# Readiness rule of the list scheduler that orders the second block's work across the engines

A Trainium2 kernel in raw Bass, reviewed for correctness before it was run.

## The reference

~~~python
import numpy as np
import jax
import jax.numpy as jnp
def _softmax(x, axis=-1):
    return jax.nn.softmax(x, axis=axis)
def _gelu(x):
    return jax.nn.gelu(x, approximate=True)
def _silu(x):
    return jax.nn.silu(x)
def _sigmoid(x):
    return jax.nn.sigmoid(x)
def _layernorm(x, axis=-1, eps=1e-05):
    m = jnp.mean(x, axis=axis, keepdims=True)
    v = jnp.var(x, axis=axis, keepdims=True)
    return (x - m) / jnp.sqrt(v + eps)
def _scatter_add(tgt, idx, src, axis=0):
    return tgt.at[idx].add(src)
def _segment_sum(src, seg, n):
    return jax.ops.segment_sum(src, seg, n)
kernel_name = 'mk_xattn_ffn_d1_seqx_r4_f78b94'
def setup_inputs(seed: int=0):
    np.random.seed(seed)
    _w = jnp.asarray
    def _rec_inputs():
        import jax
        import jax.numpy as jnp
        _rk = jax.random.key(seed)
        x = 7.22e-05 + 1 * jax.random.normal(jax.random.fold_in(_rk, 1), (4, 512, 256), jnp.float32)
        _lenS = 512 - jax.random.randint(jax.random.fold_in(_rk, 7), (4,), 0, max(1, 512 // 4) + 1, jnp.int32)
        _lenS2 = 1024 - jax.random.randint(jax.random.fold_in(_rk, 8), (4,), 0, max(1, 1024 // 4) + 1, jnp.int32)
        _ctx_1024P = jax.random.normal(jax.random.fold_in(_rk, 11), (4, 16, 256), jnp.float32)
        _ctx_1024c = jax.random.dirichlet(jax.random.fold_in(_rk, 511), 0.3 * jnp.ones((16,), jnp.float32), (4, 1024))
        _ctx_1024t = jnp.einsum('bsk,bkd->bsd', _ctx_1024c, _ctx_1024P)
        _ctx_1024t = _ctx_1024t * jax.lax.rsqrt(jnp.mean(jnp.square(_ctx_1024t)) + 1e-12) * 0.953939
        ctx_1024 = 4.13588e-05 + 0.999923 * (_ctx_1024t + 0.3 * jax.random.normal(jax.random.fold_in(_rk, 611), (4, 1024, 256), jnp.float32))
        _validS = jnp.arange(512)[None, :] < _lenS[:, None]
        _validS2 = jnp.arange(1024)[None, :] < _lenS2[:, None]
        _causal = jnp.tril(jnp.ones((512, 512), dtype=bool))
        mask_BxS2_ik0 = jnp.where(jnp.broadcast_to(_validS2[:, :], (4, 1024)), 0, 1).astype(jnp.int32)
        return (x, ctx_1024, mask_BxS2_ik0)
    x, ctx_1024, mask_BxS2_ik0 = _rec_inputs()
    def _L0_xattn_setup():
        import jax, jax.numpy as jnp
        import numpy as np
        B, S, D, H = (4, 512, 256, 16)
        DK = D // H
        def _rope(x):
            s, d = (x.shape[-2], x.shape[-1])
            inv_freq = 1.0 / 10000.0 ** (jnp.arange(0, d, 2, dtype=jnp.float32) / d)
            angles = jnp.arange(s, dtype=jnp.float32)[:, None] * inv_freq[None, :]
            ang = jnp.repeat(angles, 2, axis=-1)
            cos, sin = (jnp.cos(ang), jnp.sin(ang))
            xp = x.reshape(*x.shape[:-1], d // 2, 2)
            rot = jnp.stack((-xp[..., 1], xp[..., 0]), axis=-1).reshape(x.shape)
            return x * cos + rot * sin
        key = jax.random.key(seed)
        ks = jax.random.split(key, 8)
        scale = 1.0 / np.sqrt(D)
        return {'q': jax.random.normal(ks[0], (B, S, D), dtype=jnp.float32), 'k': jax.random.normal(ks[1], (B, S, D), dtype=jnp.float32), 'v': jax.random.normal(ks[2], (B, S, D), dtype=jnp.float32), 'mask': jax.random.randint(ks[3], (B, S), 0, 2, dtype=jnp.int32), 'w_q': jax.random.normal(ks[4], (D, D), dtype=jnp.float32) * scale, 'w_k': jax.random.normal(ks[5], (D, D), dtype=jnp.float32) * scale, 'w_v': jax.random.normal(ks[6], (D, D), dtype=jnp.float32) * scale, 'w_o': jax.random.normal(ks[7], (D, D), dtype=jnp.float32) * scale}
    _L0_xattn_all = _L0_xattn_setup()
    _L0_xattn_in = {k: v for k, v in _L0_xattn_all.items() if k in ('w_q', 'w_k', 'w_v', 'w_o')}
    del _L0_xattn_all
    def _L0_ffn_setup():
        import jax, jax.numpy as jnp
        import numpy as np
        EPS = 1e-05
        NUM_HEADS = 16
        NUM_KV_HEADS = 4
        NUM_EXPERTS = 8
        TOP_K = 2
        def _layernorm(x, w, b):
            mu = jnp.mean(x, axis=-1, keepdims=True)
            var = jnp.mean((x - mu) ** 2, axis=-1, keepdims=True)
            return (x - mu) * jax.lax.rsqrt(var + EPS) * w + b
        key = jax.random.key(seed)
        ks = jax.random.split(key, 8)
        S, B, H = (256, 4, 256)
        F = 512
        hd = H // NUM_HEADS
        qkv_out = (NUM_HEADS + 2 * NUM_KV_HEADS) * hd
        w_scale = 0.02
        return {'hidden_states': jax.random.normal(ks[0], (S, B, H), jnp.float32), 'ln1_weight': jnp.ones((H,), jnp.float32), 'ln1_bias': jnp.zeros((H,), jnp.float32), 'ln2_weight': jnp.ones((H,), jnp.float32), 'ln2_bias': jnp.zeros((H,), jnp.float32), 'qkv_weight': jax.random.normal(ks[1], (qkv_out, H), jnp.float32) * w_scale, 'proj_weight': jax.random.normal(ks[2], (H, H), jnp.float32) * w_scale, 'router_weight': jax.random.normal(ks[3], (NUM_EXPERTS, H), jnp.float32) * w_scale, 'moe_w1': jax.random.normal(ks[4], (NUM_EXPERTS, H, F), jnp.float32) * w_scale, 'moe_w2': jax.random.normal(ks[5], (NUM_EXPERTS, F, H), jnp.float32) * w_scale}
    _L0_ffn_all = _L0_ffn_setup()
    _L0_ffn_in = {k: v for k, v in _L0_ffn_all.items() if k in ('ln1_weight', 'ln1_bias', 'ln2_weight', 'ln2_bias', 'qkv_weight', 'proj_weight', 'router_weight', 'moe_w1', 'moe_w2')}
    del _L0_ffn_all
    return {'x': x, 'ctx_1024': ctx_1024, 'mask_BxS2_ik0': mask_BxS2_ik0, 'L0_xattn_w_q': _L0_xattn_in['w_q'], 'L0_xattn_w_k': _L0_xattn_in['w_k'], 'L0_xattn_w_v': _L0_xattn_in['w_v'], 'L0_xattn_w_o': _L0_xattn_in['w_o'], 'L0_ffn_ln1_weight': _L0_ffn_in['ln1_weight'], 'L0_ffn_ln1_bias': _L0_ffn_in['ln1_bias'], 'L0_ffn_ln2_weight': _L0_ffn_in['ln2_weight'], 'L0_ffn_ln2_bias': _L0_ffn_in['ln2_bias'], 'L0_ffn_qkv_weight': _L0_ffn_in['qkv_weight'], 'L0_ffn_proj_weight': _L0_ffn_in['proj_weight'], 'L0_ffn_router_weight': _L0_ffn_in['router_weight'], 'L0_ffn_moe_w1': _L0_ffn_in['moe_w1'], 'L0_ffn_moe_w2': _L0_ffn_in['moe_w2']}
def reference(x, ctx_1024, mask_BxS2_ik0, L0_xattn_w_q, L0_xattn_w_k, L0_xattn_w_v, L0_xattn_w_o, L0_ffn_ln1_weight, L0_ffn_ln1_bias, L0_ffn_ln2_weight, L0_ffn_ln2_bias, L0_ffn_qkv_weight, L0_ffn_proj_weight, L0_ffn_router_weight, L0_ffn_moe_w1, L0_ffn_moe_w2):
    import jax
    import jax.numpy as jnp
    def _L0_xattn_ref(q, k, v, mask, w_q, w_k, w_v, w_o):
        import jax, jax.numpy as jnp
        import numpy as np
        B, S, D, H = (4, 512, 256, 16)
        DK = D // H
        def _rope(x):
            s, d = (x.shape[-2], x.shape[-1])
            inv_freq = 1.0 / 10000.0 ** (jnp.arange(0, d, 2, dtype=jnp.float32) / d)
            angles = jnp.arange(s, dtype=jnp.float32)[:, None] * inv_freq[None, :]
            ang = jnp.repeat(angles, 2, axis=-1)
            cos, sin = (jnp.cos(ang), jnp.sin(ang))
            xp = x.reshape(*x.shape[:-1], d // 2, 2)
            rot = jnp.stack((-xp[..., 1], xp[..., 0]), axis=-1).reshape(x.shape)
            return x * cos + rot * sin
        def split_heads(x):
            b, s, _ = x.shape
            return x.reshape(b, s, H, DK).transpose(0, 2, 1, 3)
        query = split_heads(q @ w_q.T)
        key_ = split_heads(k @ w_k.T)
        value = split_heads(v @ w_v.T)
        query = _rope(query)
        key_ = _rope(key_)
        scores = jnp.einsum('bhqd,bhkd->bhqk', query, key_) / np.sqrt(DK)
        scores = jnp.where(mask[:, None, None, :] == 0, -10000.0, scores)
        attn = jax.nn.softmax(scores, axis=-1)
        x = jnp.einsum('bhqk,bhkd->bhqd', attn, value)
        x = x.transpose(0, 2, 1, 3).reshape(q.shape[0], -1, H * DK)
        return x @ w_o.T
    def _L0_ffn_ref(hidden_states, ln1_weight, ln1_bias, ln2_weight, ln2_bias, qkv_weight, proj_weight, router_weight, moe_w1, moe_w2):
        import jax, jax.numpy as jnp
        import numpy as np
        EPS = 1e-05
        NUM_HEADS = 16
        NUM_KV_HEADS = 4
        NUM_EXPERTS = 8
        TOP_K = 2
        def _layernorm(x, w, b):
            mu = jnp.mean(x, axis=-1, keepdims=True)
            var = jnp.mean((x - mu) ** 2, axis=-1, keepdims=True)
            return (x - mu) * jax.lax.rsqrt(var + EPS) * w + b
        S, B, H = hidden_states.shape
        hd = H // NUM_HEADS
        rep = NUM_HEADS // NUM_KV_HEADS
        scale = 1.0 / hd ** 0.5
        ln1_out = _layernorm(hidden_states, ln1_weight, ln1_bias)
        qkv = jnp.einsum('sbh,oh->sbo', ln1_out, qkv_weight)
        q = qkv[..., :NUM_HEADS * hd].reshape(S, B, NUM_HEADS, hd)
        k = qkv[..., NUM_HEADS * hd:(NUM_HEADS + NUM_KV_HEADS) * hd].reshape(S, B, NUM_KV_HEADS, hd)
        v = qkv[..., (NUM_HEADS + NUM_KV_HEADS) * hd:].reshape(S, B, NUM_KV_HEADS, hd)
        k = jnp.repeat(k, rep, axis=2)
        v = jnp.repeat(v, rep, axis=2)
        scores = jnp.einsum('sbhd,tbhd->bhst', q, k) * scale
        causal = jnp.tril(jnp.ones((S, S), bool))
        scores = jnp.where(causal, scores, jnp.finfo(scores.dtype).min)
        probs = jax.nn.softmax(scores, axis=-1)
        attn = jnp.einsum('bhst,tbhd->sbhd', probs, v).reshape(S, B, H)
        proj_out = jnp.einsum('sbh,oh->sbo', attn, proj_weight)
        hidden_after_attn = hidden_states + proj_out
        ln2_out = _layernorm(hidden_after_attn, ln2_weight, ln2_bias)
        x = ln2_out.reshape(-1, H)
        logits = jnp.einsum('th,eh->te', x, router_weight)
        gate = jax.nn.softmax(logits, axis=-1)
        top_probs, top_idx = jax.lax.top_k(gate, TOP_K)
        h_mid = jax.nn.gelu(jnp.einsum('th,ehf->etf', x, moe_w1))
        expert_out = jnp.einsum('etf,efh->eth', h_mid, moe_w2)
        e_ids = jnp.arange(NUM_EXPERTS)[:, None, None]
        weights = jnp.sum(jnp.where(top_idx[None] == e_ids, top_probs[None], 0.0), axis=-1)
        moe_out = jnp.einsum('eth,et->th', expert_out, weights).reshape(S, B, H)
        return hidden_after_attn + moe_out
    x = x + _L0_xattn_ref(_layernorm(x, axis=-1), ctx_1024, ctx_1024, mask_BxS2_ik0, L0_xattn_w_q, L0_xattn_w_k, L0_xattn_w_v, L0_xattn_w_o)
    x = x + _L0_ffn_ref(_layernorm(x, axis=-1), L0_ffn_ln1_weight, L0_ffn_ln1_bias, L0_ffn_ln2_weight, L0_ffn_ln2_bias, L0_ffn_qkv_weight, L0_ffn_proj_weight, L0_ffn_router_weight, L0_ffn_moe_w1, L0_ffn_moe_w2)
    return x
_drawn_inputs = setup_inputs
def setup_inputs(seed=0):
    import zlib
    import numpy as np
    out = dict(_drawn_inputs(seed))
    spreads = {'L0_ffn_ln1_weight': (1.0, 0.6),
     'L0_ffn_ln1_bias': (0.0, 0.8),
     'L0_ffn_ln2_weight': (1.0, 0.6),
     'L0_ffn_ln2_bias': (0.0, 0.8)}
    factors = {'L0_ffn_router_weight': 6.762, 'L0_ffn_moe_w1': 6.035, 'L0_ffn_moe_w2': 5.846}
    for name, (base, spread) in spreads.items():
        noise = np.random.default_rng([zlib.crc32(name.encode()), seed]).standard_normal(out[name].shape)
        drawn = base * np.exp(spread * noise) if base else spread * noise
        out[name] = jnp.asarray(drawn.astype(out[name].dtype))
    for name, factor in factors.items():
        out[name] = (out[name] * factor).astype(out[name].dtype)
    return out
~~~

## The kernel before

This version passed the check below.

Parts that the change does not touch are left out, as marked.

~~~python
import numpy as np
import collections
import concourse.bass as bass
from concourse import mybir
from contextlib import ExitStack
F32 = mybir.dt.float32
F32R = mybir.dt.float32r
BF16 = mybir.dt.bfloat16
I32 = mybir.dt.int32
U32 = mybir.dt.uint32
ALU = mybir.AluOpType
ACT = mybir.ActivationFunctionType
AX = mybir.AxisListType
P = 128
B, SQ, SK, D = 4, 512, 1024, 256
H, DK = 16, 16
KC = D // P
QT, KT = SQ // P, SK // P
NT = B * QT
EPS = 1e-5
MASKED = -10000.0
PAIRS = 4
UNITS = 2 * B
QUADS = 2 * UNITS
GROUPS = QUADS * KT
R_MASK = 3 * DK
R_MAX = R_MASK + 1
R_ALL = R_MAX + 2
HALF = 64
def lead(quad):
    return 3 + 0.25 * max(quad - 5, 0)
GROUP_COST = 2.3
JOB_COST = {"q": 1.4, "k": 1.4, "v": 1.4, "oP": 1.4, "xT": 1.0, "oT": 1.0, "out": 0.5}
def attention_order():
# ... lines 35 to 63 left out
    for quad in range(1, QUADS):
        first, last = when(max(8 * (quad - 1) - lead(quad - 1), 0)), when(8 * quad - lead(quad))
        todo = maxes(quad)
        timed += [(place(first + (last - first) * n / (len(todo) - 1)), j) for n, j in enumerate(todo[:-1])] + [(place(last) + 0.6, todo[-1])]
    timed.sort(key=lambda x: x[0])
    late = 1 + max(int(t) for t, j in timed if j[0] in ("max", "nm", "mxt"))
    def steps_of(g):
# ... lines 71 to 74 left out
        first, later = rest[:1], rest[1:]
        early = tops[:1] if len(tops) > 2 else []
        tops = tops[len(early):]
        steps = [("score", 4 * g)] + [("job", j) for j in early + first] + [("score", 4 * g + 1)] + [("job", j) for j in tops[:1]] + [("score", 4 * g + 2)]
        steps += [("weigh", g - 1)] * (g > 0) + [("score", 4 * g + 3)]
        for n in range(max(len(tops) - 1, len(later))):
            steps += [("job", j) for j in tops[1 + n:2 + n] + later[n:n + 1]]
        return steps
# ... lines 83 to 86 left out
    index = {j: n for n, j in enumerate(order)}
    assert len(index) == len(order)
    for b in range(1, B):
        assert index[("xT", b)] < index[("out", 4 * (b - 1))]
        assert b < 2 or index[("oT", b - 2)] < index[("xn", b)] and index[("oP", b - 2, 1)] < index[("xT", b)]
        assert index[("q", b, 1)] < index.get(("oT", b - 1), len(order))
        assert all(index[("v", b - 1, g, 1)] < index[("c", b, g)] for g in range(2))
    return order, index, before, steps, after
WARM = {GROUPS: 3, GROUPS + 1: 3, GROUPS + 2: 8}
FILL = 684
FILL_AT = range(5, 62)
def cross_attention(nc, ctx, io, xt, wide, narrow, values, ident, mv1, rates, split_dram, list_dram):
    order, index, before, group_steps, after = attention_order()
    def sb(name, shape, dt=F32):
        return ctx.enter_context(nc.sbuf_tensor(name, shape, dt))
    def sem(name):
        return ctx.enter_context(nc.semaphore(name))
# ... lines 104 to 129 left out
    NP = 8
# ... lines 131 to 140 left out
    q_dram = nc.dram_tensor("q_pieces", [B, 3, 2, P, SQ], F32, kind="Internal").ap()
    k_dram = nc.dram_tensor("k_pieces", [B, R_MAX, H, SK], F32, kind="Internal").ap()
# ... lines 143 to 159 left out
    BY_DVE = {("rope", 0, 2), ("rope", 0, 0)}
# ... lines 161 to 164 left out
    def on_act(j):
        return j[0] in ("w", "xT", "v", "mxt", "oT", "oT0", "oT1", "root0") or (j[0] in ("q", "k") and not turned_by_dve(j))
    def lo_by_pool(j):
        return j[0] == "c" and j[1] > 0 or j in (("w", "v"), ("w", "o"))
    def on_dve(j):
        return j[0] in ("xn", "xT", "max", "nm", "out", "oT", "oT0", "oT1", "oP", "oP1", "moments", "tile0", "again0", "rates0") or j in (("c", 0, 0), ("c", 0, 1)) or j in BY_DVE or (j[0] in ("q", "k") and turned_by_dve(j)) or (j[0] == "w" and not lo_by_pool(j))
    def on_pool(j):
        return lo_by_pool(j) or (j[0] == "rope" and j not in BY_DVE)
    def counted(mine):
        n, out = 0, {}
# ... lines 175 to 183 left out
    for now in group_steps:
        ring += [("score", j) if what == "score" else j for what, j in now if what == "score" or what in ("begin", "job") and in_ring(j)]
    ring_no = {j: n for n, j in enumerate(ring)}
    wide_slot, wide_before, held = {}, {}, None
    for j in order:
        if j[0] == "pair" or on_pe(j) and not in_ring(j):
            if j[0] == "oP1":
                wide_slot[j], wide_before[j] = held, None
                continue
            n = len(wide_slot) % 2 if held is None else 1 - held
            wide_slot[j] = n
            wide_before[j] = next((i for i in reversed(list(wide_slot)[:-1]) if wide_slot[i] == n), None)
# ... lines 196 to 213 left out
    def emptied(j):
        if j[0] == "score":
            return exp_done, j[1] + 1
        if j[0] == "pair":
            return exp_done, 4 * j[1] + 2
        return by_act(j) if in_ring(j) and not (j[0] in ("q", "k") and turned_by_dve(j)) else by_dve(j)
    def slot_emptied(j):
        if in_ring(j):
            return emptied(ring[ring_no[j] - 3]) if ring_no[j] >= 3 else None
        return emptied(wide_before[j]) if wide_before[j] and wide_before[j][0] != "warm" else None
    def score_bank(n):
        return wide[wide_slot["pair", n // 4]][:, n % 4, :] if ("pair", n // 4) in wide_slot and n % 4 < 2 else narrow[ring_no["score", n] % 3][:, :]
    def last_before(j, kinds):
        return next((i for i in reversed(order[:index[j]]) if i[0] in kinds), None)
# ... lines 228 to 234 left out
    def set_before(j):
        return in_sets[in_sets.index(j) - 2] if j in in_sets[2:] else None
    c_blocks = [(j[1], j[2]) for j in order if j[0] == "c" and j[1:] != (0, 0)]
    k_blocks = [j for j in blocks if j[2] < 2]
    def kept(j):
# ... lines 240 to 243 left out
    def _(sp):
# ... lines 245 to 268 left out
        def landed(u, heads):
            return quad_in if u == 0 and heads.start == 0 else stack_in[u % 3]
        def freed(u):
            if u >= 3:
# ... lines 273 to 358 left out
    def turn(engine, step, settle, b, part):
# ... lines 360 to 362 left out
        cos, sin = (tab[:, part % 2, n, :].unsqueeze(1).to_broadcast([P, 2, 512]) for n in range(2))
        if part < 2 and not taken:
            n = k_blocks.index(("rope", b, part))
            step(engine.tensor_scalar(keep[n % 2][:, :], keep[n % 2][:, :].bitcast(I32), 0.0, 0.0, ALU.is_equal, ALU.is_equal))
            settle()
            step(engine.tensor_tensor(a[:, :, :], a[:, :, :], keep[n % 2][:, :].unsqueeze(1).to_broadcast([P, 2, 512]), ALU.mult))
            settle()
        if part < 2 or not taken:
            step(engine.tensor_tensor(z[:, :, :], a[:, :, :], cos, ALU.mult))
            settle()
# ... lines 373 to 383 left out
    def _(pool):
# ... lines 385 to 400 left out
        for j in order:
            if not on_pool(j):
                continue
            if j[0] == "c":
# ... lines 405 to 433 left out
        fetch(1)
        for n in range(len(pieces)):
            _, chunks, cols, dst = pieces[n]
            raw, hi = (t[n % 3][:, :, :].rearrange("p a b -> p (a b)")[:, 0:chunks * cols] for t in (raws, his))
# ... lines 438 to 443 left out
            pool.dma_start(dst[1], raw).then_inc(split_out[n % 3], 16)
            if n + 2 < len(pieces):
                fetch(n + 2)
        for i in range(3):
            pool.wait_ge(split_out[i], 32 * len(range(i, len(pieces), 3)))
    @block.scalar
    def _(act):
# ... lines 451 to 461 left out
        def job(j):
            kind = j[0]
            if kind == "rate":
                tiles = slice(0, QT) if j[1] == 0 else slice(QT, NT)
                act.wait_ge(var_set, j[1] + 1)
                nc.scalar.activation(std[:, tiles], varc[:, tiles], ACT.Sqrt).then_inc(std_set, 1)
            if not on_act(j):
                return
            if kind == "root0":
# ... lines 471 to 479 left out
            if kind in ("xT", "oT", "oT0", "oT1"):
                before_it = last_before(j, ("q", "oP"))
                if before_it is not None:
                    act.wait_ge(*by_pe(before_it))
                dst, src = xT_hi[:, turned(j), :], slot[:, turned(j), :]
# ... lines 485 to 522 left out
        for g, now in enumerate(group_steps):
            if g in FILL_AT:
                fill(FILL_AT.index(g))
            for what, j in now:
                if what == "score":
                    exponential(j)
                elif what == "weigh" and j % 8 == 7:
                    take_out(j // 8)
                elif what == "job" and j[0] == "pair":
                    exponential(4 * g)
                    exponential(4 * g + 1)
# ... lines 534 to 537 left out
        for j in after:
            job(j)
        act.wait_ge(filled, 16 * len(FILL_AT))
    @block.vector
    def _(dve):
# ... lines 543 to 566 left out
        for j in order:
# ... lines 568 to 571 left out
            if kind == "mask":
                masks()
                continue
            if not on_dve(j):
                continue
            if on_pe(j):
# ... lines 578 to 644 left out
            elif kind == "out":
                b, first = j[1] // 4, 64 * (j[1] % 4)
                if b > 0 and first == 0:
                    dve.wait_ge(*by_pe(("oT", b - 1)))
                if first == 0 and b + 1 < B:
                    dve.wait_ge(*by_pe(("xT", b + 1)))
                if j[1] > 0:
# ... lines 652 to 693 left out
    def _(pe):
        pe.wait_ge(ident_in, 16)
        def product(out, left, right, part=None):
            passes = [(a, c, k) for a, c in ((0, 0), (0, 1), (1, 0)) for k in range(KC)]
            for n, (a, c, k) in enumerate(passes):
                if part is None or n // KC in part:
                    last = nc.tensor.matmul(out, left(a, k), right(c, k), start=n == 0, stop=n == len(passes) - 1)
            return last
        def weight(w, cols=slice(0, D)):
# ... lines 703 to 707 left out
        def project_inputs(j):
            kind = j[0]
            if kind == "q" and j[2] == 0:
                pe.wait_ge(*by_dve(("xT", j[1])))
                pe.wait_ge(*by_splitter(("w", "q")))
            elif kind == "k" and j[3] == 0:
                pe.wait_ge(*by_splitter(("c", j[1], j[2])))
                pe.wait_ge(*by_splitter(("w", "k")))
            elif kind == "v" and j[1:] == (0, 0, 0):
                pe.wait_ge(*by_splitter(("w", "v")))
            elif kind == "oP":
# ... lines 719 to 755 left out
        def job(j):
            if j[0] == "pair":
                pair(j[1])
            if not on_pe(j):
                return
            kind = j[0]
# ... lines 762 to 772 left out
            elif kind == "max":
                quad, hp, qt, kh = j[1:]
                u, h = quad // 2, 2 * (quad % 2) + hp
                if (quad, hp, qt, kh) == (0, 0, 0, 0):
                    pe.wait_ge(quad_in, 96)
                if (hp, qt, kh) == (0, 0, 0) and (quad % 2 == 0 and quad > 0 or quad == 1):
                    pe.wait_ge(stack_in[u % 3], 64 * (u // 3 + 1))
                for i in (1, 0):
# ... lines 781 to 791 left out
            elif kind == "out":
                pe.wait_ge(outT_set, j[1] + 1)
                for qt in range(QT):
                    last = nc.tensor.transpose(slot[:, 0, P * qt:P * qt + P], outT[:, P * qt:P * qt + P], ident[:, :])
            elif kind in ("oP0", "oP1"):
                project_inputs(j)
                k = int(kind[2])
                for t in range(QT) if k == 0 else range(2 * j[2], 2 * j[2] + 2):
                    for n, (a, c) in enumerate(((0, 0), (0, 1), (1, 0))):
                        last = nc.tensor.matmul(slot[:, t // 2, D * (t % 2):D * (t % 2) + D], (xT_hi, xT_lo)[a][:, k, P * t:P * t + P], (w_hi, w_lo)[c]["o"][:, k, :],
                                                start=(k, n, t % 2) == (0, 0, 0), stop=(k, n, t % 2) == (1, 2, 1))
            elif kind in ("oT", "oT0", "oT1"):
                pe.wait_ge(*by_dve(("out", 4 * j[1] + (1 if kind == "oT0" else 3))))
                for k in range(KC)[turned(j)]:
                    for t in range(QT):
                        last = nc.tensor.transpose(slot[:, k, P * t:P * t + P], attn[:, t, P * k:P * k + P], ident[:, :])
            last.then_inc(pe_done, 1)
        def score(n):
            g, hq = divmod(n, 4)
            u, quad, kt = g // 16, g // 8, g % 8
            h, r = 2 * (quad % 2) + hq // 2, HALF * (hq % 2)
            if kt == 0 and hq == 0:
                pe.wait_ge(maxrow_in[quad % 2], 32 * (quad // 2 + 1))
            if ("score", n) in ring_no and slot_emptied(("score", n)):
                pe.wait_ge(*slot_emptied(("score", n)))
            nc.tensor.matmul(score_bank(n), kst[u % 3][r:r + R_ALL, h, P * kt:P * kt + P],
                             qst[u % 3][r:r + R_ALL, h, :], start=True, stop=True).then_inc(score_ready, 1)
        def weigh(g):
            b, kt = g // 32, g % 8
            pe.wait_ge(exp_done, 4 * g + 4)
            if g == 0:
                pe.wait_ge(values_prepared, 3)
            if g % 32 == 0:
                pe.wait_ge(*by_act(("v", b, 1, 1)))
            if kt == 0 and g > 0:
                pe.wait_ge(outT_set, g // 8)
            for hq in range(4):
                h = 4 * (g // 8 % 4) + hq
                last = nc.tensor.matmul(values[32 * hq:32 * hq + DK + 1, :], vaug[b % 2][:, kt, h, :], probs[:, (4 * g + hq) % NP, :],
                                        start=kt == 0, stop=kt == KT - 1)
            last.then_inc(pv_done, 1)
        for j in before:
            job(j)
        for now in group_steps:
            for what, j in now:
                if what == "score":
                    score(j)
                elif what == "weigh":
                    weigh(j)
                elif what == "begin":
                    begin(j)
                elif what == "finish":
                    finish(j)
                else:
                    job(j)
        weigh(GROUPS - 1)
        for j in after:
            job(j)
E_, F, EH = 8, 512, 4
FC = F // P
REP = H // EH
QKV = D + 2 * EH * DK
LEAST = -3.4028234663852886e38
TOKENS = B * SQ
TILES = 2 * TOKENS // P + E_ - 1
ROWS = (E_ - 1) * TOKENS + TILES * P
WIDE = D + 2
FAR = 1 << 24
EAGER = 0
def second_block_order():
    work = {"moments": ("DVE", 1.8), "firstd": ("DVE", 0.7), "root": ("ACT", 0.9), "again": ("DVE", 0.8), "rates": ("DVE", 0.8), "first": ("ACT", 2.1), "T": ("PE", 0.6), "Thi": ("ACT", 1.4),
            "Tlo": ("DVE", 0.7), "qkv": ("PE", 1.2), "qkvout": ("ACT", 0.5), "score": ("DVE", 0.0, 1.5, 2.0, 2.5), "top": ("DVE", 0.95), "exps": ("ACT", 0.9), "shares": ("DVE", 1.45), "v0": ("ACT", 0.42),
            "mix": ("DVE", 0.0, 0.7, 1.0, 1.25), "ao": ("PE", 0.4, 0.8, 1.2, 1.6), "Ahi": ("ACT", 0.55), "Alo": ("DVE", 0.7), "keep": ("ACT", 2.1), "proj": ("PE", 0.9), "hadd": ("DVE", 0.7), "res": ("POOL", 1.4),
            "stats": ("DVE", 2.7), "rn": ("DVE", 0.45), "n2": ("ACT", 2.1), "twin": ("ACT", 1.05), "ids": ("DVE", 0.2), "T2": ("PE", 0.6), "full2": ("ACT", 0.8), "router": ("PE", 1.3),
            "gates": ("DVE", 2.7), "rexp": ("ACT", 0.9), "rank": ("PE", 0.8), "place": ("DVE", 1.8), "scatter": ("POOL", 10.3)}
    needs = {("firstd", 0): [], ("moments", 0): [], ("root", 0, 0): [("moments", 0)], ("again", 0): [("root", 0, 0)], ("root", 0, 1): [("again", 0)], ("rates", 0): [("root", 0, 1)]}
    def add(item, *after):
        needs[item] = [i for i in after if i[1] >= 0]
    for j in range(QT):
        add(("first", j), ("rates", 0 if j > 0 else -1), ("T", j - 1, KC - 1))
        add(("keep", j), ("rates", 0 if j > 0 else -1), ("res", j - 2), ("n2", j - 2), ("qkvout", j, B - 1))
        for k in range(KC):
            add(("T", j, k), ("first", j), ("firstd", j if j == 0 else -1), ("Thi", j - 1, k) if j < 2 else ("Thi", j, 0) if k else ("Thi", j - 1, KC - 1))
            add(("Thi", j, k), ("T", j, k), ("qkv", j - 1, B - 1), ("Tlo", j - 1, k))
            add(("Tlo", j, k), ("Thi", j, k))
            add(("Ahi", j, k), ("ao", j, B - 1), ("proj", j - 1, B - 1))
            add(("Alo", j, k), ("Ahi", j, k))
            add(("T2", j, k), ("n2", j), (("Thi", j, 1) if j == QT - 1 else ("full2", j, 0)) if k else ("full2", j - 1, KC - 1) if j > 0 else ("Thi", 1, 1))
            add(("full2", j, k), ("T2", j, k), ("router", j - 1))
        for s in range(B):
            add(("qkv", j, s), ("Tlo", j, KC - 1), ("qkvout", j - (s < 2), (s + 2) % B))
            add(("qkvout", j, s), ("qkv", j, s), ("mix", j - 2, B - 1), ("v0", j - 2))
            if s > 0:
                add(("score", j, s), ("qkvout", j, s), ("qkvout", j, s - 1), ("ao", j - 1, s))
                add(("mix", j, s), ("shares", j), ("mix", j, s - 1) if s > 1 else ("mix", -1, s))
            add(("ao", j, s), ("mix", j, s) if s > 0 else ("v0", j), ("Alo", j - 1, KC - 1))
            add(("proj", j, s), ("Alo", j, KC - 1), ("hadd", j, 0) if s > 1 else ("hadd", j - 1, 1))
        for half in range(2):
            add(("hadd", j, half), ("proj", j, 2 * half + 1), ("keep", j))
        add(("v0", j), ("qkvout", j, 0), ("ao", j - 1, 0))
        add(("top", j), *(("score", j, s) for s in range(1, B)))
        add(("exps", j), ("top", j))
        add(("shares", j), ("exps", j))
        add(("res", j), ("hadd", j, 1), ("hadd", j, 0))
        add(("stats", j), ("hadd", j, 1), ("hadd", j, 0), ("rn", j - 1))
        add(("root", j, 2), ("stats", j))
        add(("rn", j), ("root", j, 2), ("n2", j - 1))
        add(("n2", j), ("rn", j), ("scatter", j - 2))
        add(("twin", j), ("n2", j))
        add(("ids", j), ("scatter", j - 2))
        add(("router", j), ("full2", j, 0), ("full2", j, KC - 1), ("place", j - 1))
        add(("gates", j), ("router", j), ("place", j - 1))
        add(("rexp", j), ("gates", j))
        add(("rank", j), ("gates", j))
        add(("place", j), ("rank", j), ("rexp", j), ("ids", j))
        add(("scatter", j), ("place", j), ("twin", j), ("scatter", j - 1))
    def cost_of(i):
        costs = work[i[0]][1:]
        return costs[i[2]] if len(costs) > 1 else costs[0]
    users = collections.defaultdict(list)
    for i in needs:
        for n in needs[i]:
            users[n].append(i)
    to_end = {}
    while len(to_end) < len(needs):
        for i in needs:
            if all(u in to_end for u in users[i]):
                to_end[i] = cost_of(i) + max([to_end[u] + 0.25 for u in users[i]], default=0)
    free, ended, order = collections.Counter(), {}, []
    while len(ended) < len(needs):
        ready = [i for i in needs if i not in ended and all(n in ended for n in needs[i])]
        def begin(i):
            return max([free[work[i[0]][0]]] + [ended[n] + 0.25 for n in needs[i]])
        item = min(ready, key=lambda i: begin(i) - EAGER * to_end[i])
        engine, cost = work[item[0]][0], cost_of(item)
        free[engine] = ended[item] = begin(item) + cost
        order.append((begin_of(ended, item, cost), item))
    return [item for _, item in sorted(order, key=lambda x: x[0])]
def begin_of(ended, item, cost):
    return ended[item] - cost
def second_block(nc, ctx, io, xt, wide, narrow, values, w1, w2, split_dram, ident, lncol, mv1, rates, list_dram, out, table, keep, far, y_first, y_in):
    order = second_block_order()
    index = {item: n for n, item in enumerate(order)}
    (w1_hi, w1_lo), (w2_hi, w2_lo) = w1, w2
    def sb(name, shape, dt=F32):
        return ctx.enter_context(nc.sbuf_tensor(name, shape, dt))
    def sem(name):
        return ctx.enter_context(nc.semaphore(name))
    router, tiny = sb("router", [P, KC, E_]), sb("tiny2", [P, 3 * QT + 2])
    qkvw_hi = w2_hi[:, E_ - 1, :, :].rearrange("p f d -> p (f d)")[:, 0:KC * QKV].rearrange("p (k n) -> p k n", k=KC)
    qkvw_lo = w2_lo[:, E_ - 1, :, :].rearrange("p f d -> p (f d)")[:, 0:KC * QKV].rearrange("p (k n) -> p k n", k=KC)
    projw_hi, projw_lo = w2_hi[:, E_ - 2, 0:KC, :], w2_lo[:, E_ - 2, 0:KC, :]
    below, every = sb("below", [P, P], BF16), sb("every", [P, P], BF16)
    iota = sb("iota", [P, E_])
    steps39, upto = sb("steps39", [P, TILES]), sb("upto", [P, E_, E_])
    lane, turns = sb("lane", [P, 1]), sb("turns", [P, TILES])
    var1, std1 = sb("var1", [P, QT - 1, B]), sb("std1", [P, QT - 1, B])
    rate1, rate2, shift1, shift2 = rates
    stats = sb("stats2", [P, B, 6])
    mv = sb("mv2", [P, B, 2])
    varc, std, rstd, shift = (sb(n, [P, B]) for n in ("varc2", "std2", "rstd2", "shift2c"))
    hs = [sb(f"h{i}", [P, B, D]) for i in range(2)]
    norm = sb("norm", [P, B, D])
    lists = [sb(f"lists{i}", [P, 2, B, WIDE]) for i in range(2)]
    full, full2 = sb("full", [P, KC, 512]), sb("full2", [P, KC, 512])
    yT_hi, yT_lo = w1_hi[:, E_ - 2, :, :], w1_lo[:, E_ - 2, :, :]
    aT_hi, aT_lo = w1_hi[:, E_ - 1, :, :], w1_lo[:, E_ - 1, :, :]
    qkvs = [sb(f"qkv{i}", [P, B, QKV]) for i in range(2)]
    SLOT = (0, 1, 3, 6)
    prod = sb("prod", [P, 10, D])
    stats1 = sb("stats1", [P, QT, 6])
    sc, share = sb("sc", [P, B, B, H]), sb("share", [P, B - 1, B, H])
    top, den = sb("top", [P, B - 1, H]), sb("den", [P, B - 1, H])
    logits = sb("logits", [P, B, E_ + 2])
    inv, gsum = sb("inv", [P, B]), sb("gsum", [P, B])
    best = sb("best", [P, B, 8])
    which = sb("which", [P, B, 8], U32)
    chosen, both = sb("chosen", [P, 2, B, E_]), sb("both", [P, B, E_], BF16)
    base = [sb(f"base{i}", [P, E_]) for i in range(2)]
    pos, posf = sb("pos", [P, B, E_]), sb("posf", [P, 2, B])
    rows_to = sb("rows_to", [P, QT, 2, B], U32)
    tokid = sb("tokid", [P, QT, 2, B], U32)
    many = sb("many", [P, E_])
    tiles_i, tiles_f, ends = sb("tiles_i", [P, E_], I32), sb("tiles_f", [P, E_]), sb("ends", [P, E_])
    before, farther, shorter = (prod[:, i:i + 2, :].rearrange("p s d -> p (s d)")[:, 0:TILES * (E_ - 1)].rearrange("p (n e) -> p n e", e=E_ - 1) for i in (0, 2, 4))
    stride, fewer = sb("stride", [P, E_ - 1]), sb("fewer", [P, E_ - 1])
    found, past = prod[:, 6, 0:3 * TILES].rearrange("p (r n) -> p r n", r=3), prod[:, 7, 0:TILES]
    T_bank, T2_bank = narrow[0:2]
    qkv_banks = [wide[0][:, i, 0:QKV] for i in range(2)]
    ao_banks = [wide[1][:, i, :] for i in range(2)]
    proj_bank = narrow[2]
    router_bank, rank_bank, total_bank = values[:, 0:B * E_], values[:, B * E_:2 * B * E_], values[:, 2 * B * E_:2 * B * E_ + E_]
    xv = xt[:, :, :].rearrange("p (s t) d -> p s t d", s=B)
    pe_done, act_done, dve_done = sem("pe_done2"), sem("act_done2"), sem("dve_done2")
    dve_step = sem("dve_step2")
    first_in, const_in, router_in, small_in = sem("lncol_in"), sem("const_in2"), sem("router_in"), [sem("wqkv_in"), sem("wproj_in")]
    expert_in, x_out = sem("expert_in"), sem("x_out")
    sum_out = [sem(f"sum_out{j}") for j in range(QT)]
    scattered = [sem(f"scattered{j}") for j in range(QT)]
    table_set = sem("table_set")
    ON_PE = ("T", "qkv", "ao", "proj", "T2", "router", "rank")
    ON_ACT = ("root", "first", "Thi", "qkvout", "exps", "v0", "Ahi", "keep", "n2", "twin", "full2", "rexp")
    ON_DVE = ("moments", "again", "rates", "Tlo", "score", "top", "shares", "mix", "Alo", "hadd", "stats", "rn", "gates", "place", "ids", "firstd")
    def counted(kinds):
        n, out = 0, {}
        for item in order:
            if item[0] in kinds:
                n += 1
                out[item] = n
        return out
    pe_no, act_no, dve_no = counted(ON_PE), counted(ON_ACT), counted(ON_DVE)
    def by_pe(*item):
        return pe_done, pe_no[item]
    def by_act(*item):
        return act_done, act_no[item]
    def by_dve(*item):
        return dve_done, dve_no[item]
    def group_rows(j, tokens, a):
        return qkvs[j % 2][:, tokens, a:a + EH * DK].unsqueeze(2)
    def keys(j, s):
        return group_rows(j, slice(0, s + 1), D).to_broadcast([P, s + 1, REP, EH * DK])
    def values_of(j, tokens):
        return group_rows(j, tokens, D + EH * DK)
    def first_bank(j, k):
        return T2_bank if j < 2 and k == 1 else T_bank
    def turned_bank(j, k):
        return T_bank if (j, k) == (QT - 1, 1) else T2_bank
    def by_turn(a):
        return a.rearrange("p t (r e) -> p t r e", r=REP)
    block = ctx.enter_context(nc.Block())
    @block.sync
    def _(sp):
        def load_expert(e):
            for i, (hi, lo) in enumerate((w1, w2)):
                for n, dst in enumerate((hi, lo)):
                    sp.dma_start(dst[:, e, :, :].rearrange("p k n -> p (k n)").bitcast(F32), split_dram[("w1", "w2")[i]][e][n]).then_inc(expert_in, 16)
        sp.dma_start(lncol[:, :, :], io["lncol"]).then_inc(first_in, 16)
        for i, (name, hi, lo) in enumerate((("wqkv", qkvw_hi, qkvw_lo), ("wproj", projw_hi, projw_lo))):
            for n, dst in enumerate((hi, lo)):
                sp.dma_start(dst[:, :, :].rearrange("p k n -> p (k n)").bitcast(F32), split_dram[name][n]).then_inc(small_in[i], 16)
        for tile, name in ((iota, "iota"), (base[0], "region"), (below.bitcast(mybir.dt.uint16), "below"), (every.bitcast(mybir.dt.uint16), "every"), (steps39, "steps39"), (lane, "lane"), (turns, "turns")):
            sp.dma_start(tile[:, :], io[name]).then_inc(const_in, 16)
        sp.dma_start(tokid[:, :, :, :], io["tokid"]).then_inc(const_in, 16)
        sp.dma_start(upto[:, :, :], io["upto"]).then_inc(const_in, 16)
        sp.dma_start(router[:, :, :], io["router"].rearrange("(k p) n -> p k n", p=P)).then_inc(router_in, 16)
        sum_rows = out.rearrange("(s t p) d -> t p s d", s=B, p=P)
        for j in range(QT):
            sp.dma_start(sum_rows[j], xv[:, :, j, :]).then_inc(x_out, 16)
        for e in range(E_ - 2):
            load_expert(e)
        sp.wait_ge(*by_pe("proj", QT - 1, B - 1))
        for e in range(E_ - 2, E_):
            load_expert(e)
        sp.wait_ge(expert_in, 64 * E_)
        sp.wait_ge(table_set, 2)
        starts = [sp.value_load(table[0:1, 1, n:n + 1], min_val=0, max_val=ROWS - P) for n in range(EARLY)]
        for j in range(QT):
            sp.wait_ge(scattered[j], 16 * 8)
        for n in range(EARLY):
            sp.dma_start(y_first[:, n, :].bitcast(U32), list_dram[bass.ds(starts[n], P), :]).then_inc(y_in[n], 16)
        for j in range(QT):
# ... lines 1053 to 1072 left out
    def _(act):
        tabled = [item for item in order if item[0] in ("root", "exps", "rexp")]
        def load_table_for_next(item):
            if tabled.index(item) + 1 < len(tabled):
                comes = tabled[tabled.index(item) + 1][0]
                if (comes == "root") != (item[0] == "root"):
                    nc.scalar.activation(tiny[:, tabled.index(item):tabled.index(item) + 1], ident[:, 0:1], ACT.Sqrt if comes == "root" else ACT.Exp)
        for item in order:
            kind = item[0]
            if kind == "root":
                j, r = item[1:]
                act.wait_ge(*by_dve(("moments", "again", "stats")[r], j))
# ... lines 1085 to 1163 left out
    def _(dve):
# ... lines 1165 to 1179 left out
        for item in order:
            kind = item[0]
            if kind not in ON_DVE:
                continue
            if own > 0:
# ... lines 1185 to 1197 left out
            elif kind == "again":
                dve.wait_ge(*by_act("root", item[1], 0))
                step(nc.vector.reciprocal(rate1[:, 1:, :], std1[:, :, :]))
                settle()
# ... lines 1202 to 1206 left out
            elif kind == "rates":
                dve.wait_ge(*by_act("root", item[1], 1))
                step(nc.vector.reciprocal(rate2[:, 1:, :], std1[:, :, :]))
                step(nc.vector.scalar_tensor_tensor(out=shift1[:, 1:, :], in0=mv1[:, 1:, :, 0], scalar=-1.0, in1=rate1[:, 1:, :], op0=ALU.mult, op1=ALU.mult))
# ... lines 1211 to 1263 left out
            elif kind == "rn":
                j = item[1]
                dve.wait_ge(*by_act("root", j, 2))
                if j > 0:
                    dve.wait_ge(*by_act("n2", j - 1))
# ... lines 1269 to 1359 left out
    def _(pe):
# ... lines 1361 to 1370 left out
        for item in order:
            kind = item[0]
            if kind not in ON_PE:
                continue
            j = item[1]
            if kind in ("T", "T2"):
                k = item[2]
                bank = first_bank(j, k) if kind == "T" else turned_bank(j, k)
                if kind == "T2" and (j, k) == (QT - 1, 1):
                    pe.wait_ge(*by_act("Thi", j, 1))
                elif kind == "T2" and (j, k) == (0, 0):
                    pe.wait_ge(*by_act("Thi", 1, 1))
                elif kind == "T" and j < 2:
                    if j > 0:
                        pe.wait_ge(*by_act("Thi", j - 1, k))
# ... lines 1386 to 1388 left out
                pe.wait_ge(*by_act("first" if kind == "T" else "n2", j))
                if kind == "T" and j == 0:
                    pe.wait_ge(*by_dve("firstd", 0))
                for s in range(B):
# ... lines 1393 to 1441 left out
EARLY = 2
WARM_END, WARM_LANDED, WARM_FIRST = 45, 12, 8
WARM = {("T", 0, 0): 22, ("qkv", 0, 0): 10, ("qkv", 1, 0): 8}
SLOTS = 8
LANES = 4
PIECES = 6
def experts_block(nc, ctx, wide, narrow, values, w1, w2, ident, lncol, list_dram, out, table, keep, far, y_first, y_in):
    (w1_hi, w1_lo), (w2_hi, w2_lo) = w1, w2
    def sb(name, shape, dt=F32):
        return ctx.enter_context(nc.sbuf_tensor(name, shape, dt))
    def sem(name):
        return ctx.enter_context(nc.semaphore(name))
# ... lines 1454 to 1608 left out
def tables():
# ... lines 1610 to 1618 left out
    return {"tab": np.ascontiguousarray(turn), "ident": np.eye(P, dtype=np.float32), "iota": np.tile(experts, (P, 1)),
            "region": np.tile(TOKENS * experts, (P, 1)), "below": np.where(rows[:, None] < rows[None, :], one, np.uint16(0)),
            "every": np.full((P, P), one), "tokid": np.ascontiguousarray(tokid), "steps39": np.tile(np.arange(TILES, dtype=np.float32), (P, 1)), "lane": rows[:, None], "turns": np.tile(16.0 * ((np.arange(TILES, dtype=np.float32) - 1) // LANES), (P, 1)).astype(np.float32),
            "upto": np.tile((experts[None, :, None] >= experts[None, None, :]).astype(np.float32), (P, 1, 1))}
def program(nc, io, out):
    with ExitStack() as ctx:
        xt = ctx.enter_context(nc.sbuf_tensor("xt", [P, NT, D], F32))
        wide = [ctx.enter_context(nc.psum_tensor(f"wide{i}", [P, 2, 512], F32)) for i in range(2)]
        narrow = [ctx.enter_context(nc.psum_tensor(f"narrow{i}", [P, 512], F32)) for i in range(3)]
        values = ctx.enter_context(nc.psum_tensor("values", [P, 512], F32))
        ident = ctx.enter_context(nc.sbuf_tensor("ident", [P, P], F32))
        mv1 = ctx.enter_context(nc.sbuf_tensor("mv1", [P, QT, B, 2], F32))
        rates = [ctx.enter_context(nc.sbuf_tensor(n, [P, QT, B], F32)) for n in ("rate1", "rate2", "shift1", "shift2")]
        split_dram = {n: [nc.dram_tensor(f"{n}_{half}", [P, size], F32, kind="Internal").ap() for half in ("hi", "lo")] for n, size in (("wqkv", KC * QKV), ("wproj", KC * D))}
        for n in ("w1", "w2"):
            split_dram[n] = [[nc.dram_tensor(f"{n}_{half}{e}", [P, KC * F], F32, kind="Internal").ap() for half in ("hi", "lo")] for e in range(E_)]
        list_dram = nc.dram_tensor("list_rows", [ROWS, WIDE], U32, kind="Internal").ap()
        with ExitStack() as part:
            cross_attention(nc, part, io, xt, wide, narrow, values, ident, mv1, rates, split_dram, list_dram)
        w1 = [ctx.enter_context(nc.sbuf_tensor(f"w1_{n}", [P, E_, KC, F], F32R)) for n in ("hi", "lo")]
        w2 = [ctx.enter_context(nc.sbuf_tensor(f"w2_{n}", [P, E_, FC, D], F32R)) for n in ("hi", "lo")]
        table = ctx.enter_context(nc.sbuf_tensor("table", [1, 3, TILES], I32))
        keep = ctx.enter_context(nc.sbuf_tensor("keep", [P, TILES], I32))
        far = ctx.enter_context(nc.sbuf_tensor("far", [P, TILES], U32))
        y_first = ctx.enter_context(nc.sbuf_tensor("y_first", [P, EARLY, WIDE], F32))
        y_in = [ctx.enter_context(nc.semaphore(f"y_in{i}")) for i in range(SLOTS)]
        lncol = ctx.enter_context(nc.sbuf_tensor("lncol", [P, 4, KC], F32))
# ... lines 1646 to 1649 left out
def kernel(**inputs):
# ... lines 1651 to 1653 left out
    T = np.ascontiguousarray
# ... lines 1655 to 1670 left out
    io = {n: nc.dram_tensor("in_" + n, v.shape, mybir.dt.from_np(v.dtype), kind="ExternalInput").ap() for n, v in arrays.items()}
    out = nc.dram_tensor("out", (B * SQ, D), F32, kind="ExternalOutput").ap()
# ... lines 1673 to 1676 left out
~~~

## The change

`second_block_order` builds one list of work items by greedy scheduling over estimated costs, and every engine then emits its own items in that order. The change lets an item with a third index (a chunk, a sequence or a half) become ready only once the item of the same kind and trip with the next lower index has been scheduled. `root` is exempt because its third index names a use rather than a piece of one result. Pieces of one result are thus always issued in ascending order, so a wait on the last piece also covers the earlier ones.

~~~diff
--- before.py
+++ after.py
@@ -918,9 +918,9 @@
             if all(u in to_end for u in users[i]):
                 to_end[i] = cost_of(i) + max([to_end[u] + 0.25 for u in users[i]], default=0)
     free, ended, order = collections.Counter(), {}, []
     while len(ended) < len(needs):
-        ready = [i for i in needs if i not in ended and all(n in ended for n in needs[i])]
+        ready = [i for i in needs if i not in ended and all(n in ended for n in needs[i]) and (i[0] == "root" or len(i) < 3 or i[:2] + (i[2] - 1,) in ended or i[:2] + (i[2] - 1,) not in needs)]
         def begin(i):
             return max([free[work[i[0]][0]]] + [ended[n] + 0.25 for n in needs[i]])
         item = min(ready, key=lambda i: begin(i) - EAGER * to_end[i])
         engine, cost = work[item[0]][0], cost_of(item)
~~~

## The check

The check is the build for the chip, then a run in the instruction-level simulator with its race detector on. The run must end, and the outputs must be finite and agree with the reference within bounds. The ways it can end:

A. it passes
B. a data race: two accesses to the same memory (SBUF, PSUM or DRAM) that nothing orders, a PSUM bank conflict among them
C. a semaphore race: a wait that different increments can meet, or an increment or clear that is not ordered with a wait and can change what the wait sees
D. deadlock or hang: instructions wait on each other for ever, whether the build finds the cycle, the simulator stops, or the run times out
E. NaN or inf turns up in an output or on the way
F. wrong values: finite, but they differ from the reference by more than the check allows
G. a read of memory that was never written or still holds another tile's data, or an access out of bounds
H. the build refuses the kernel: no space, an operand or instruction that the hardware rules do not allow, or a check of the builder such as low-precision accumulation
I. the chip stops the program with an error

## The review, before the run

Only the order of the second block's items can change. No buffer, operand, bank or wait expression is edited, and the first block's order comes from `attention_order`.

**Can the scheduler get stuck?** An empty `ready` would make `min` raise, so a need running from a lower index to a higher one of the same kind and trip must be excluded.
- `T(j,1)` needs `Thi(j,0)` for j≥2, and `T2(j,1)` needs `full2(j,0)` for j<3. Both ascend.
- `qkv(j,2)` and `qkv(j,3)` need `qkvout(j,0)` and `qkvout(j,1)`. Of `qkvout`, `qkv(j,0)` and `qkv(j,1)` need only trip j-1.
- `proj(j,2)` and `proj(j,3)` need `hadd(j,0)`, which needs `proj(j,1)`. This ascends.
- `T2(3,0)` needs `full2(2,1)`, which leads back to trip 2 and never to `T2(3,1)`.
- `score` and `mix` start at s=1, so their predecessor is absent and `not in needs` frees them. `("root", j, 2)` is exempt.

Two-element items are cut off by `len(i) < 3` before `i[2]` is read. The added edges close no cycle.

**Does the final sort keep the new order?** Items of one kind share one engine. The later piece therefore begins no earlier than `free[engine]`, the end of the earlier piece. The only zero costs are for `score` and `mix` at s=0, which do not exist. Sorting by begin time preserves the rule and every entry of `needs`.

**Semaphore counts.** `pe_no`, `act_no` and `dve_no` are recounted from the new list by `counted`. The item set is unchanged: 18 PE items per trip, 72 in all. Each of these semaphores counts one engine's items in that engine's program order, and the visible waits ask for an item's own number. For example, `pe.wait_ge(*by_act("Thi", j, 1))` moves with its item. The visible item waits on "again", "rates", "rn" and "T2" match entries in `needs`. A topological order of those edges cannot deadlock.

**What actually moves?** With `EAGER = 0`, ties go to insertion order, which is already ascending. `Thi`, `Tlo`, `Ahi`, `Alo`, `qkv`, `ao`, `proj` and `hadd` therefore already appear to ascend.

The realistic exception is trip 3. `T2(3,1)` needs `n2(3)` and `Thi(3,1)`, while `T2(3,0)` needs `n2(3)` and `full2(2,1)`. By the cost table, `n2(3)` can start about 5 µs after `rn(2)`, and `full2(2,1)` ends near 6 µs at best. Chunk 1 could formerly go first, and now it follows chunk 0.

**PSUM in that case.** `turned_bank(3,1)` is `T_bank` and `turned_bank(3,0)` is `T2_bank`, so the two transposes touch different banks. `T2(3,1)` waits for `Thi(3,1)`, the last reader of `T_bank`. `T2(3,0)` needs the drain `full2(2,1)`. `router(3)` needs both `full2` pieces, so it is placed behind both in either order. The Trainium skill's PSUM page describes bank collisions between engines. The bank ownership edges here are unchanged.

**SBUF reuse.** `full2` is single and its rewrite needs `router(j-1)`. Reuse of `lists[j % 2]` is held by `n2(j)` needing `scatter(j-2)`. `first(j)` needs `T(j-1,1)`, which now provably follows `T(j-1,0)`. `qkv` needs only `Tlo(j,1)`, and the new rule guarantees that `Tlo(j,0)` precedes it.

**Side tables.** `tabled` holds 6 root, 4 exps and 4 rexp items, 14 in all, which fits `tiny` with 3·QT+2 = 14 columns. The warm-up keys are `T(0,0)`, `qkv(0,0)` and `qkv(1,0)`, all far from trip 3.

**Numerics.** The arithmetic inside each item is the same, and `product`-style accumulation stays within one item.

**Least trust.** The omitted engine bodies deserve the least. A wait there without a matching entry in `needs`, or a buffer protected only by the old accidental order, could show under a new order. The new order is stricter and more regular, which makes that unlikely.

A 0.91, B 0.03, C 0.01, D 0.03, E 0.002, F 0.008, G 0.005, H 0.004, I 0.001

Forecast: A.

## The result

The version passed the check.

## An earlier try

An earlier version of this change failed with a data race:

~~~text
RaceCondition: Single-core race (core 0)
READ(w1_hi) without proper synchronization with prior op WRITE(w1_hi) which is Activation instruction #670, but this READ is only synchronized with Activation instructions through #666.
Prior Instruction I-6909 : ACT Activation out=[dt.float32r@w1_hi_set+6144:[[8192, 128], [1, 512]]] in=[dt.float32@narrow0_set:[[512, 128], [1, 512]], dt.float32@lncol_set+2:[[8, 128], [1, 1]], dt.float32@lncol_set:[[8, 128], [1, 1]], 0] func=ActivationFunctionType.Identity  update:S[act_done2]++1
Current Instruction I-7694 :  PE Matmult wait:S[wqkv_in]>=32 out=[dt.float32@wide0_set:[[1024, 128], [1, 384]]] in=[dt.float32r@w2_hi_set+7168:[[8192, 128], [1, 384]], dt.float32r@w1_hi_set+6144:[[8192, 128], [1, 128]]] start_tensor_calc=True stop_tensor_calc=False tile_size=(128, 128) tile_position=(0, 0) 
~~~

From that version to this one:

~~~diff
--- before.py
+++ after.py
@@ -851,19 +851,19 @@
 FC = F // P
 REP = H // EH
 QKV = D + 2 * EH * DK
 LEAST = -3.4028234663852886e38
 TOKENS = B * SQ
 TILES = 2 * TOKENS // P + E_ - 1
 ROWS = (E_ - 1) * TOKENS + TILES * P
 WIDE = D + 2
 FAR = 1 << 24
-EAGER = 0.04
+EAGER = 0
 def second_block_order():
     work = {"moments": ("DVE", 1.8), "firstd": ("DVE", 0.7), "root": ("ACT", 0.9), "again": ("DVE", 0.8), "rates": ("DVE", 0.8), "first": ("ACT", 2.1), "T": ("PE", 0.6), "Thi": ("ACT", 1.4),
             "Tlo": ("DVE", 0.7), "qkv": ("PE", 1.2), "qkvout": ("ACT", 0.5), "score": ("DVE", 0.0, 1.5, 2.0, 2.5), "top": ("DVE", 0.95), "exps": ("ACT", 0.9), "shares": ("DVE", 1.45), "v0": ("ACT", 0.42),
             "mix": ("DVE", 0.0, 0.7, 1.0, 1.25), "ao": ("PE", 0.4, 0.8, 1.2, 1.6), "Ahi": ("ACT", 0.55), "Alo": ("DVE", 0.7), "keep": ("ACT", 2.1), "proj": ("PE", 0.9), "hadd": ("DVE", 0.7), "res": ("POOL", 1.4),
             "stats": ("DVE", 2.7), "rn": ("DVE", 0.45), "n2": ("ACT", 2.1), "twin": ("ACT", 1.05), "ids": ("DVE", 0.2), "T2": ("PE", 0.6), "full2": ("ACT", 0.8), "router": ("PE", 1.3),
             "gates": ("DVE", 2.7), "rexp": ("ACT", 0.9), "rank": ("PE", 0.8), "place": ("DVE", 1.8), "scatter": ("POOL", 10.3)}
     needs = {("firstd", 0): [], ("moments", 0): [], ("root", 0, 0): [("moments", 0)], ("again", 0): [("root", 0, 0)], ("root", 0, 1): [("again", 0)], ("rates", 0): [("root", 0, 1)]}
     def add(item, *after):
         needs[item] = [i for i in after if i[1] >= 0]
@@ -913,19 +913,19 @@
         for n in needs[i]:
             users[n].append(i)
     to_end = {}
     while len(to_end) < len(needs):
         for i in needs:
             if all(u in to_end for u in users[i]):
                 to_end[i] = cost_of(i) + max([to_end[u] + 0.25 for u in users[i]], default=0)
     free, ended, order = collections.Counter(), {}, []
     while len(ended) < len(needs):
-        ready = [i for i in needs if i not in ended and all(n in ended for n in needs[i])]
+        ready = [i for i in needs if i not in ended and all(n in ended for n in needs[i]) and (i[0] == "root" or len(i) < 3 or i[:2] + (i[2] - 1,) in ended or i[:2] + (i[2] - 1,) not in needs)]
         def begin(i):
             return max([free[work[i[0]][0]]] + [ended[n] + 0.25 for n in needs[i]])
         item = min(ready, key=lambda i: begin(i) - EAGER * to_end[i])
         engine, cost = work[item[0]][0], cost_of(item)
         free[engine] = ended[item] = begin(item) + cost
         order.append((begin_of(ended, item, cost), item))
     return [item for _, item in sorted(order, key=lambda x: x[0])]
 def begin_of(ended, item, cost):
     return ended[item] - cost
~~~

## Why

The change touches only the order of the list that the compute engines walk. Operands, banks and wait expressions stay as they were, and `counted` renumbers the semaphores from the new list.

**The riskiest place is a need on the last piece only.** `add(("qkv", j, s), ("Tlo", j, KC - 1), ...)` names chunk 1, yet `qkv` contracts over both chunks. Chunk 0 is covered only if `Tlo(j,0)` stands before `Tlo(j,1)` in the DVE's order. `Tlo(j,0)` in turn needs `Thi(j,0)`. The semaphores are running counts, so of that engine's own items, reaching a number proves only those that stand earlier in its program.

**The earlier try shows the break.** It had `EAGER = 0.04` and no piece rule. The write at `w1_hi_set+6144` is 6·1024, the start of `yT_hi`, chunk 0. Its `lncol` offsets 0 and 2 are also chunk 0, and it reads `narrow0`, which is `T_bank`. So it is a `Thi(j,0)`.

The read takes the first 128 columns there against `w2_hi_set+7168`, which is 7·1024, the start of `qkvw_hi`. Its output is 384 columns at the start of `wide0`, so it is in `qkv(j,0)`. The read was synchronized through Activation #666, and the write was #670.

For j≥2 this inversion is impossible, because `T(j,1)` needs `Thi(j,0)`. For j<2 `first_bank` gives the chunks separate banks, so they are free to swap. The trip is therefore 0 or 1. The wait on `wqkv_in` does not settle it, and the line that issues it is left out.

**Why a nonzero `EAGER` invites it.** The score subtracts `EAGER * to_end[i]`. Of the two chunks, `qkv` names `Tlo(j,1)` alone, so everything behind `qkv` hangs on that chunk. `Tlo(1,0)` feeds only `Thi(2,0)`, which waits for `qkv(1,3)` anyway. Trip 0 is alike, one trip earlier. Chunk 1 thus has the longer path and is preferred where both chunks can begin at about the same time. The scheduler is misled because the need on chunk 0 was never written.

**What holds now.** `EAGER = 0` removes that preference, and ties go to insertion order. The new test requires `i[:2] + (i[2] - 1,) in ended`. Pieces of one kind share one engine, so a later piece begins no earlier than `free[engine]`, which is at or past the end of the earlier one. All items that exist have positive cost, so the final sort keeps the order. `T`, `Thi`, `Tlo`, `Ahi` and `Alo` therefore ascend, which also covers `proj` with its need on `Alo(j, KC - 1)` and `first(j)` with its need on `T(j-1, KC - 1)`.

**No stuck scheduler.** Needs within one trip run upward: `T(j,1)` on `Thi(j,0)`, `T2(j,1)` on `full2(j,0)`, `qkv(j,2)` on `qkvout(j,0)`, `proj(j,2)` on `hadd(j,0)`. Had one run downward, `ready` could have become empty and `min` would have raised.

**Slips that could break it.** Sorting by a key that does not rise along each engine's schedule could undo the rule. So could splitting one kind over two engines, since `in ended` means only "already scheduled". Both are reasoning, not run.

**Not settled.** The version before had `EAGER = 0` without the rule and passed, so the check did not need the rule at that setting. By the two diffs, the failing version differs from the version before only in `EAGER`, so that term brought the race out; from this version it differs in two places. No run of `EAGER = 0.04` with the rule is shown. Whether the rule moved any item at `EAGER = 0` is not shown either.

## On a chip

The costs in `work` are the code's own estimates, and nothing shown measures on a chip whether this order is faster or slower. The Trainium skill's ScalarE page reports errors of up to 165 ULP for `exp` and 58 for `sqrt`, measured on trn2 for inputs in [1,2), and both functions are used in this block.

## The review in hindsight

The review was right. The step that meets the earlier failure is the line "`qkv` needs only `Tlo(j,1)`, and the new rule guarantees that `Tlo(j,0)` precedes it." That is the access that raced in the earlier try, where `qkv(j,0)` read chunk 0 of `yT_hi` while ordered only behind earlier Activation work. The review also showed that the final sort keeps the rule, because one kind runs on one engine and each existing piece has positive cost.

Its observation that with `EAGER = 0` ties fall to insertion order fits the earlier runs: the version before passed without the rule, and the one with `EAGER = 0.04` did not.

The discussion of `T2(3,1)` remains an estimate, and its 5 µs is a lower bound, since `stats(3)` also needs `hadd(3,1)` and `n2(3)` also needs `scatter(1)`. No run shows whether chunk 1 ever went first there. The banks do not depend on it, since the two transposes use different banks; that `("router", j)` needs both `full2` pieces only places the item and does not change its wait.

## What to carry to other kernels

When a scheduler decides program order and waits are running counts, a wait on the last piece covers that engine's other pieces only if they stand earlier in the engine's program. Look for needs that name only the last index, such as `("Tlo", j, KC - 1)`, and ask what keeps the lower indices in front. A change to a priority term can break that hidden order without touching a wait, as the earlier try with `EAGER = 0.04` did. A need written for the scheduler places the item but does not change the wait. Either write every need out and make the wait reach the highest count among the pieces, or make the order an explicit rule, and check that the rule closes no cycle and survives the final sort.
